# A change to a kernel

A Trainium2 kernel in raw Bass. Each change is traced through the code before it is run; then its result is given, and at the end why.

## The kernel

This version passes the check below. Parts that the changes do not touch are left out, as marked.

~~~python
from contextlib import ExitStack
import concourse.bass as bass
from concourse import mybir
ALU = mybir.AluOpType
ACT = mybir.ActivationFunctionType
AX = mybir.AxisListType
F32 = mybir.dt.float32
F32R = mybir.dt.float32r
BF16 = mybir.dt.bfloat16
U32 = mybir.dt.uint32
P = 128
D = 512
KD = D // P
ROUND = 12582912.0
LN_EPS = 1e-5
def at(count):
    return count + 1
class Phase(ExitStack):
# ... lines 19 to 21 left out
    def semaphore(self, name):
# ... lines 23 to 34 left out
class Pair:
    def __init__(self, ctx, nc, name, shape):
        self.hi = ctx.enter_context(nc.sbuf_tensor(name + "_hi", shape, F32R))
        self.lo = ctx.enter_context(nc.sbuf_tensor(name + "_lo", shape, F32R))
def f32(ap):
    return ap.bitcast(F32)
def matmul3(pe, out, w, x, first, last):
    pe.matmul(out, w[1], x[0], start=first, stop=False)
    pe.matmul(out, w[0], x[1], start=False, stop=False)
    return pe.matmul(out, w[0], x[0], start=False, stop=last)
def part(pair, *index):
    return pair.hi[index], pair.lo[index]
class Flow:
    def __init__(self, ctx, nc, name):
        self.mm = ctx.semaphore(name + "_product")
        self.hi = ctx.semaphore(name + "_hi_written")
        self.lo = ctx.semaphore(name + "_lo_written")
# ... lines 52 to 58 left out
def attention0(nc, banks, X, eps, ident, x_dram, ctx_dram, ctxT_dram, w_dram, B, S):
    T = B * S // P
    QT = S // P
    KT = 2 * QT
    SCALE = float(D) ** -0.5
    with Phase(nc) as ctx:
        def sb(name, shape, dt=F32):
            return ctx.enter_context(nc.sbuf_tensor("a0_" + name, shape, dt))
        def sem(name):
            return ctx.semaphore("a0_" + name)
        def pair(name, shape):
            return Pair(ctx, nc, "a0_" + name, shape)
        def flow(name):
            return Flow(ctx, nc, "a0_" + name)
        W = [pair(n, [P, KD, D]) for n in ("wq", "wk", "wv", "wo")]
        wq, wk, wv, wo = W
        wraw = [sb(f"wraw{j}", [P, KD, D]) for j in range(2)]
# ... lines 76 to 78 left out
        rstd = sb("rstd", [P, T])
# ... lines 80 to 83 left out
        V = pair("V", [P, KT, D])
# ... lines 85 to 88 left out
        oT = pair("oT", [P, KD, S])
        nmax = sb("nmax", [P, QT])
        den = sb("den", [P, QT])
        rden = sb("rden", [P, QT])
# ... lines 93 to 103 left out
        s_scores, s_nmax, s_exp, s_rden = sem("scores"), sem("nmax"), sem("exp"), sem("rden")
        s_proj, s_added = sem("projected"), sem("added")
# ... lines 106 to 128 left out
        def _(act):
# ... lines 130 to 135 left out
            with act.Fori(0, B) as i:
# ... lines 137 to 153 left out
                for t in range(QT):
                    act.wait_ge(s_nmax, at(i * QT + t + 1))
                    act.activation(probs[:, t, :], bank[t][:], ACT.Exp, bias=nmax[:, t:t + 1],
                                   accum_out=den[:, t:t + 1]).then_inc(s_exp, 1)
# ... lines 158 to 168 left out
        def _(dve):
# ... lines 170 to 177 left out
            with dve.Fori(0, B) as i:
# ... lines 179 to 186 left out
                for n, (f, dst, b0, scale) in enumerate(((q, qT, 2, SCALE), (k, kT, 4, 1.0))):
                    for m in range(2):
                        dve.wait_ge(f.hi, at(i * 2 + m + 1))
                        cols = slice(0, S) if n == 0 else slice(S, 2 * S)
# ... lines 191 to 214 left out
                for t in range(QT):
                    dve.wait_ge(s_proj, at(i * QT + t + 1))
                    dve.wait_ge(s_rden, at(i * QT + t + 1))
                    row = X[:, bass.ds(i * QT + t, 1), :]
# ... lines 219 to 278 left out
def bitlinear_weights(nc, banks, eps, ones, w_dram, wq, gamma):
    N = 3
    FR = w_dram[0].shape[1] * w_dram[0].shape[2]
    CH = 4
    C = FR // CH
    with Phase(nc) as ctx:
        def sb(name, shape, dt=F32):
            return ctx.enter_context(nc.sbuf_tensor("bw_" + name, shape, dt))
        def sem(name):
            return ctx.semaphore("bw_" + name)
# ... lines 289 to 296 left out
        s_sc, s_min, s_done = sem("scaled"), sem("min"), sem("ternary")
# ... lines 298 to 336 left out
def ffn0(nc, banks, X, eps, ident, ones, w_dram, b_dram, T):
    H = w_dram[0].shape[2]
    NH = H // 512
    KH = H // P
    with Phase(nc) as ctx:
        def sb(name, shape, dt=F32):
            return ctx.enter_context(nc.sbuf_tensor("f0_" + name, shape, dt))
        def sem(name):
            return ctx.semaphore("f0_" + name)
        wg, wv = (sb(n, [P, KD, H], BF16) for n in ("wg", "wv"))
        wo = sb("wo", [P, KH, D], BF16)
# ... lines 348 to 355 left out
        rstd = sb("rstd", [P, T])
# ... lines 357 to 375 left out
        xb, ob = banks[6][:].bitcast(BF16), banks[7]
# ... lines 377 to 383 left out
        s_g, s_gb, s_gs, s_v, s_vb, s_h = (sem(n) for n in ("gate", "gate_biased", "silu", "val", "val_biased", "h"))
        s_ah, s_ahc, s_rh, s_sh, s_so, s_hr, s_hq = (sem(n) for n in (
            "absmax_h", "absmax_h_clipped", "rh", "sh", "so", "h_rounded", "hq"))
        s_hT, s_hTc, s_out, s_added = sem("hqT_product"), sem("hqT_copied"), sem("out"), sem("added")
# ... lines 388 to 395 left out
        def _(pool):
# ... lines 397 to 399 left out
            def out_bias(t):
                pool.wait_ge(s_xn, at(t + 1))
                row = X[:, bass.ds(t, 1), :]
# ... lines 403 to 457 left out
        def _(dve):
# ... lines 459 to 483 left out
            def hidden(t):
                dve.wait_ge(s_sgv, at(2 * t + 2))
                for j in range(NH):
                    cols = slice(j * 512, (j + 1) * 512)
# ... lines 488 to 508 left out
            def add(t):
                dve.wait_ge(s_out, at(t + 1))
                dve.wait_ge(s_bo, at(t + 1))
                dve.wait_ge(s_so, at(t + 1))
                row = X[:, bass.ds(t, 1), :]
                dve.scalar_tensor_tensor(row, ob[:].rearrange("p (a n) -> p a n", a=1), so[:], row, ALU.mult,
                                         ALU.add).then_inc(s_added, 1)
# ... lines 516 to 576 left out
def keys_values1(nc, banks, X, eps, eps_rms, ident, ones, xT, ctxT_dram, wk_dram, wv_dram, bk_dram, bv_dram, qn_dram, kn_dram,
                 k_dram, v_dram, B, S, G):
    T = B * S // P
    QT = S // P
    HD = P
    with Phase(nc) as ctx:
        def sb(name, shape, dt=F32):
            return ctx.enter_context(nc.sbuf_tensor("kv_" + name, shape, dt))
        def sem(name):
            return ctx.semaphore("kv_" + name)
        wk, wv = (Pair(ctx, nc, "kv_" + n, [P, KD, D]) for n in ("wk", "wv"))
        wraw = sb("wraw", [P, KD, D])
        bk = sb("bk", [P, G])
# ... lines 590 to 593 left out
        std, rstd = sb("std", [P, T]), sb("rstd", [P, T])
# ... lines 595 to 597 left out
        kf, ksq, kstd, rk, kw = (sb(n, [P, G, S]) for n in ("kf", "ksq", "kstd", "rk", "kw"))
        vf = sb("vf", [P, QT, D])
        K = Pair(ctx, nc, "kv_K", [P, G, S])
        V = Pair(ctx, nc, "kv_V", [P, QT, D])
        tb, kb, sb2, vb = banks[0:2], banks[2:4], banks[4:6], banks[6:8]
        s_small, s_w, s_whi, s_wlo, s_wn = (sem(n) for n in ("small_loaded", "w_loaded", "w_hi", "w_lo", "norm_weight"))
        s_stats, s_mv, s_std, s_rstd = sem("stats"), sem("mean_var"), sem("std"), sem("rstd")
# ... lines 605 to 607 left out
        s_k, s_kf, s_ksq, s_sum, s_kstd, s_rk, s_kw = (sem(n) for n in (
            "k_product", "k_biased", "k_squared", "k_sum", "k_std", "k_rstd", "k_normed"))
        s_khi, s_klo, s_v, s_vf, s_vhi, s_vlo = (sem(n) for n in ("k_hi", "k_lo", "v_product", "v_biased", "v_hi", "v_lo"))
# ... lines 611 to 615 left out
        def _(sp):
            sp.dma_start(wraw[:], wk_dram).then_inc(s_w, 16)
            sp.dma_start(bk[:], bk_dram).then_inc(s_small, 16)
            sp.dma_start(qn[:], qn_dram).then_inc(s_small, 16)
            sp.dma_start(kn[:], kn_dram).then_inc(s_small, 16)
            sp.dma_start(bv[:], bv_dram.partition_broadcast(P)).then_inc(s_small, 16)
            sp.dma_start(cTraw[:], ctxT_dram[:, :, 0:S]).then_inc(s_c, 16)
            sp.wait_ge(s_wlo, at(1))
            sp.dma_start(wraw[:], wv_dram).then_inc(s_w, 16)
            with sp.Fori(0, B - 1) as i:
                sp.wait_ge(s_clo, at(i + 1))
                sp.dma_start(cTraw[:], ctxT_dram[:, :, bass.ds(i * S + S, S)]).then_inc(s_c, 16)
        @block.gpsimd
        def _(pool):
            with pool.Fori(0, B) as i:
                pool.wait_ge(s_klo, at(i + 1))
                for n, t in enumerate((K.hi, K.lo)):
                    pool.dma_start(k_dram[n][:, :, bass.ds(i * S, S)], f32(t[:])).then_inc(s_kst, 16)
                pool.wait_ge(s_vlo, at(i + 1))
                for n, t in enumerate((V.hi, V.lo)):
                    pool.dma_start(v_dram[n][:, bass.ds(i * QT, QT), :], f32(t[:])).then_inc(s_vst, 16)
# ... lines 637 to 640 left out
        def _(act):
            for j, w in enumerate((wk, wv)):
                act.wait_ge(s_w, at(16 * (j + 1)))
                act.activation(w.hi[:], wraw[:], ACT.Copy).then_inc(s_whi, 1)
                if j == 0:
                    act.wait_ge(s_mv, at(T))
                    act.activation(std[:], mv[:, :, 1], ACT.Sqrt, bias=eps[:]).then_inc(s_std, 1)
            act.wait_ge(s_small, at(64))
            with act.Fori(0, B) as i:
                act.wait_ge(s_c, at(i * 16 + 16))
                act.wait_ge(s_v, at(i * QT))
                act.activation(cT.hi[:], cTraw[:], ACT.Copy).then_inc(s_chi, 1)
                for g in range(G):
                    act.wait_ge(s_kf, at(i * G + g + 1))
                    act.activation(ksq[:, g, :], kf[:, g, :], ACT.Square).then_inc(s_ksq, 1)
                for t in range(QT):
                    act.wait_ge(tr.mm, at(i * QT + t + 1))
                    act.wait_ge(s_small, at(64))
                    act.activation(xT.hi[:, :, bass.ds(i * S + t * P, P)], tb[t][:].rearrange("p (k s) -> p k s", k=KD),
                                   ACT.Copy).then_inc(tr.hi, 1)
                for m in range(2):
                    act.wait_ge(s_sum, at(i * 2 + m + 1))
                    act.activation(kstd[:, 2 * m:2 * m + 2, :], sb2[m][:].rearrange("p (k s) -> p k s", k=2),
                                   ACT.Sqrt, bias=eps_rms[:], scale=1.0 / HD).then_inc(s_kstd, 1)
                act.wait_ge(s_vf, at(i * QT + QT))
                act.wait_ge(s_stored, at(i))
                act.activation(V.hi[:], vf[:], ACT.Copy).then_inc(s_vhi, 1)
                act.wait_ge(s_kw, at(i + 1))
                act.activation(K.hi[:], kw[:], ACT.Copy).then_inc(s_khi, 1)
        @block.vector
        def _(dve):
            layernorm_stats(dve, (s_stats, s_mv), X, stats, mv, T)
            dve.wait_ge(s_std, at(1))
            dve.reciprocal(rstd[:], std[:]).then_inc(s_rstd, 1)
            for j, w in enumerate((wk, wv)):
                dve.wait_ge(s_whi, at(j + 1))
                dve.tensor_tensor(w.lo[:], wraw[:], f32(w.hi[:]), ALU.subtract).then_inc(s_wlo, 1)
            dve.wait_ge(s_rstd, at(1))
            dve.wait_ge(s_small, at(64))
            dve.tensor_tensor(wn[:], qn[:], kn[:], ALU.mult).then_inc(s_wn, 1)
            dve.wait_ge(s_wn, at(1))
            with dve.Fori(0, B) as i:
                dve.wait_ge(s_chi, at(i + 1))
                dve.tensor_tensor(cT.lo[:], cTraw[:], f32(cT.hi[:]), ALU.subtract).then_inc(s_clo, 1)
                for t in range(QT):
                    col = bass.ds(i * QT + t, 1)
                    dve.tensor_scalar(xn[:, t:t + 1, :], X[:, col, :], mv[:, col, 0], rstd[:, col],
                                      ALU.subtract, ALU.mult).then_inc(s_xn, 1)
                for g in range(G):
                    dve.wait_ge(s_k, at(i * 2 + g // 2 + 1))
                    dve.wait_ge(s_kw, at(i))
                    dve.tensor_scalar(kf[:, g, :], kb[g // 2][:, (g % 2) * S:(g % 2 + 1) * S], bk[:, g:g + 1], None,
                                      ALU.add).then_inc(s_kf, 1)
                for t in range(QT):
                    dve.wait_ge(tr.hi, at(i * QT + t + 1))
                    cols = bass.ds(i * S + t * P, P)
                    dve.tensor_tensor(xT.lo[:, :, cols], tb[t][:].rearrange("p (k s) -> p k s", k=KD),
                                      f32(xT.hi[:, :, cols]), ALU.subtract).then_inc(tr.lo, 1)
                for t in range(QT):
                    dve.wait_ge(s_v, at(i * QT + t + 1))
                    dve.wait_ge(s_vlo, at(i))
                    dve.tensor_tensor(vf[:, t, :], vb[t][:], bv[:], ALU.add).then_inc(s_vf, 1)
                dve.wait_ge(s_kstd, at(i * 2 + 2))
                dve.reciprocal(rk[:], kstd[:]).then_inc(s_rk, 1)
                dve.wait_ge(s_rk, at(i + 1))
                dve.wait_ge(s_kf, at(i * G + G))
                dve.wait_ge(s_klo, at(i))
                dve.scalar_tensor_tensor(kw[:], kf[:], wn[:], rk[:], ALU.mult, ALU.mult).then_inc(s_kw, 1)
                dve.wait_ge(s_vhi, at(i + 1))
                dve.wait_ge(s_stored, at(i))
                dve.tensor_tensor(V.lo[:], vf[:], f32(V.hi[:]), ALU.subtract).then_inc(s_vlo, 1)
                dve.wait_ge(s_khi, at(i + 1))
                dve.tensor_tensor(K.lo[:], kw[:], f32(K.hi[:]), ALU.subtract).then_inc(s_klo, 1)
        @block.tensor
        def _(pe):
            with pe.Fori(0, B) as i:
                pe.wait_ge(s_wlo, at(1))
                pe.wait_ge(s_clo, at(i + 1))
                pe.wait_ge(s_kf, at(i * G))
                for g in range(G):
                    for c in range(KD):
                        last = matmul3(pe, kb[g // 2][:, (g % 2) * S:(g % 2 + 1) * S],
                                       part(wk, slice(None), c, slice(g * P, (g + 1) * P)),
                                       part(cT, slice(None), c), c == 0, c == KD - 1)
                    if g % 2:
                        last.then_inc(s_k, 1)
                for t in range(QT):
                    pe.wait_ge(s_xn, at(i * QT + t + 1))
                    for c in range(KD):
                        last = pe.transpose(tb[t][:, c * P:(c + 1) * P], xn[:, t, c * P:(c + 1) * P], ident[:])
                    last.then_inc(tr.mm, 1)
                pe.wait_ge(s_wlo, at(2))
                for t in range(QT):
                    pe.wait_ge(s_vf, at(i * QT + t))
                    for c in range(KD):
                        last = matmul3(pe, vb[t][:], part(cT, slice(None), c, slice(t * P, (t + 1) * P)),
                                       part(wv, slice(None), c), c == 0, c == KD - 1)
                    last.then_inc(s_v, 1)
                for m in range(2):
                    pe.wait_ge(s_ksq, at(i * G + 2 * m + 2))
                    pe.matmul(sb2[m][:], ones[:], ksq[:, 2 * m:2 * m + 2, :].rearrange("p k s -> p (k s)"),
                              start=True, stop=True).then_inc(s_sum, 1)
def attention1(nc, banks, X, ident, ones, xT, mask_dram, wq_dram, wo_dram, bq_dram, k_dram, v_dram, B, S, G):
    QT = S // P
    NB = 2
    C = NB * S
    NC = B // NB
    HG = 4
    CT = C // P
    U = NC * HG
    HD = P
    RMS_EPS = 1e-6
    with Phase(nc) as ctx:
        def sb(name, shape, dt=F32):
            return ctx.enter_context(nc.sbuf_tensor("a1_" + name, shape, dt))
        def sem(name):
            return ctx.semaphore("a1_" + name)
        def pair(name, shape):
            return Pair(ctx, nc, "a1_" + name, shape)
        wq, wo = pair("wq", [P, KD, HG * HD]), pair("wo", [P, HG, D])
        wraw = sb("wraw", [P, KD, D])
        bq = sb("bq", [P, G * HG])
        bqg = sb("bqg", [P, HG])
# ... lines 764 to 771 stand in the diff
        ssq = sb("ssq", [P, HG, CT])
        mhalf = sb("mhalf", [P, CT])
        rq = sb("rq", [P, HG, CT])
        nmax, den, rden = (sb(n, [P, 2, CT]) for n in ("nmax", "den", "rden"))
        qb, scb, ptb, ob, ssb = banks[0:2], banks[2:4], banks[4:6], banks[6], banks[7]
        s_small, s_const, s_bqg = sem("small_loaded"), sem("constants"), sem("group_bias")
        s_wload = ctx.queue_semaphore("a1_w_loaded")
        s_wqhi, s_wqlo, s_wohi, s_wolo = sem("wq_hi"), sem("wq_lo"), sem("wo_hi"), sem("wo_lo")
        s_k, s_v = sem("K_loaded"), sem("V_loaded")
        fq, ft, fo = (Flow(ctx, nc, "a1_" + n) for n in ("q", "pT", "oT"))
        s_sq, s_ssq, s_ssqc, s_rq = sem("q_squared"), sem("q_sum"), sem("q_sum_copied"), sem("q_rstd")
        s_sc, s_masked, s_nmax, s_exp, s_rden, s_p = (sem(n) for n in (
            "scores", "masked", "nmax", "exp", "rden", "probs"))
        s_out, s_added = sem("out"), sem("added")
        ctx.start()
        block = ctx.enter_context(nc.Block())
        @block.sync
# ... lines 789 to 818 stand in the diff
                pool.wait_ge(s_wqlo, at(g + 1))
                pool.dma_start(wraw[:], wo_dram[:, bass.ds(g * HG, HG), :]).then_inc(s_wload, 16)
            def wo_lo(g, more):
                pool.wait_ge(s_wohi, at(g + 1))
                pool.tensor_tensor(wo.lo[:], wraw[:], f32(wo.hi[:]), ALU.subtract).then_inc(s_wolo, 1)
                if more:
# ... lines 825 to 843 stand in the diff
        @block.scalar
        def _(act):
            def wq_hi(g):
                act.wait_ge(s_wload, g * 32 + 16)
                act.wait_ge(fq.mm, at(g * U))
                act.wait_ge(fq.lo, at(g * U))
                act.activation(wq.hi[:], wraw[:], ACT.Copy).then_inc(s_wqhi, 1)
                act.activation(bqg[:], bq[:, bass.ds(g * HG, HG)], ACT.Copy).then_inc(s_bqg, 1)
            def wo_hi(g):
# ... lines 853 to 1087 stand in the diff
def router(nc, banks, X, eps, ident, xT, combine, rw_dram, sdb_dram, T, E):
    TOP = 2
    with Phase(nc) as ctx:
        def sb(name, shape, dt=F32):
            return ctx.enter_context(nc.sbuf_tensor("r_" + name, shape, dt))
        def sem(name):
            return ctx.semaphore("r_" + name)
        rw = sb("rw", [P, KD, E])
        sdb = sb("sdb", [P, D])
        stats = sb("stats", [P, T, 6])
        mv = sb("mv", [P, T, 2])
        std, rstd = sb("std", [P, T]), sb("rstd", [P, T])
        xn = [sb(f"xn{j}", [P, D]) for j in range(2)]
        xt = [sb(f"xt{j}", [P, KD, P]) for j in range(2)]
        logits = sb("logits", [P, T, E])
        nmax = sb("nmax", [P, T])
        ex = sb("ex", [P, T, E])
        top = sb("top", [P, T, 8])
        topi = sb("topi", [P, T, 8], U32)
        atf = sb("atf", [P, T, 8])
        expert = sb("expert", [P, E])
        hot = sb("hot", [P, T, TOP, E])
        tsum, rsum = sb("tsum", [P, T]), sb("rsum", [P, T])
        tb, lb = banks[0:2], banks[2:4]
        s_ld, s_const = sem("loaded"), sem("constants")
        s_stats, s_mv, s_std, s_rstd = sem("stats"), sem("mean_var"), sem("std"), sem("rstd")
        s_xn, s_bias, s_tr, s_xt, s_hi, s_lo = (sem(n) for n in ("xn", "bias_added", "transposed", "xt", "xT_hi", "xT_lo"))
        s_log, s_logc, s_nmax, s_sub, s_exp, s_top, s_at = (sem(n) for n in (
            "logits", "logits_copied", "nmax", "sub", "exp", "top", "at"))
        s_atf, s_sum, s_rsum, s_hot, s_comb = (sem(n) for n in ("atf", "sum", "rsum", "hot", "combine"))
        ctx.start()
        block = ctx.enter_context(nc.Block())
        @block.sync
        def _(sp):
            sp.dma_start(rw[:], rw_dram).then_inc(s_ld, 16)
            sp.dma_start(sdb[:], sdb_dram.partition_broadcast(P)).then_inc(s_ld, 16)
        @block.gpsimd
        def _(pool):
            pool.iota(expert[:], pattern=[[1, E]], base=0, channel_multiplier=0,
                      allow_small_or_imprecise_dtypes=True).then_inc(s_const, 1)
            pool.memset(combine[:, :, E:], 1.0).then_inc(s_const, 1)
            pool.wait_ge(s_ld, at(32))
            with pool.Fori(0, T) as t:
                pool.wait_ge(s_xn, at(t + 1))
                row = X[:, bass.ds(t, 1), :]
                pool.tensor_tensor(row, row, sdb[:].rearrange("p (a n) -> p a n", a=1), ALU.add).then_inc(s_bias, 1)
        @block.scalar
        def _(act):
            act.wait_ge(s_mv, at(T))
            act.activation(std[:], mv[:, :, 1], ACT.Sqrt, bias=eps[:]).then_inc(s_std, 1)
            with act.Fori(0, T // 2) as i:
                for j in range(2):
                    act.wait_ge(s_tr, at(i * 2 + j + 1))
                    act.wait_ge(s_log, at(i * 2))
                    act.wait_ge(s_lo, at(i * 2))
                    act.activation(xt[j][:], tb[j][:].rearrange("p (k s) -> p k s", k=KD), ACT.Copy).then_inc(s_xt, 1)
                    act.wait_ge(s_xt, at(i * 2 + j + 1))
                    act.wait_ge(s_std, at(1))
                    act.activation(xT.hi[:, :, bass.ds(i * 2 * P + j * P, P)], xt[j][:], ACT.Copy).then_inc(s_hi, 1)
            act.wait_ge(s_sub, at(1))
            act.activation(ex[:], logits[:], ACT.Exp).then_inc(s_exp, 1)
        @block.vector
        def _(dve):
            layernorm_stats(dve, (s_stats, s_mv), X, stats, mv, T)
            dve.wait_ge(s_std, at(1))
            dve.reciprocal(rstd[:], std[:]).then_inc(s_rstd, 1)
            dve.wait_ge(s_rstd, at(1))
            def norm(t, j, first=False):
                col = bass.ds(t, 1)
                if not first:
                    dve.wait_ge(s_tr, at(t - 1))
                dve.tensor_scalar(xn[j][:].rearrange("p (a n) -> p a n", a=1), X[:, col, :], mv[:, col, 0], rstd[:, col],
                                  ALU.subtract, ALU.mult).then_inc(s_xn, 1)
            def rest(t, j):
                dve.wait_ge(s_hi, at(t + 1))
                cols = bass.ds(t * P, P)
                dve.tensor_tensor(xT.lo[:, :, cols], xt[j][:], f32(xT.hi[:, :, cols]), ALU.subtract).then_inc(s_lo, 1)
                dve.wait_ge(s_log, at(t + 1))
                dve.tensor_copy(logits[:, bass.ds(t, 1), :], lb[j][:, 0:E].rearrange("p (a n) -> p a n", a=1))\
# ... lines 1167 to 1169 left out
            with dve.Fori(0, T // 2 - 1) as i:
# ... lines 1171 to 1176 left out
            dve.tensor_reduce(nmax[:], logits[:], AX.X, ALU.max).then_inc(s_nmax, 1)
            dve.wait_ge(s_nmax, at(1))
            dve.tensor_tensor(logits[:], logits[:], nmax[:].unsqueeze(2).broadcast_to([P, T, E]),
                              ALU.subtract).then_inc(s_sub, 1)
            dve.wait_ge(s_exp, at(1))
# ... lines 1182 to 1188 left out
            dve.tensor_tensor(tsum[:], top[:, :, 0], top[:, :, 1], ALU.add).then_inc(s_sum, 1)
            dve.wait_ge(s_sum, at(1))
            dve.reciprocal(rsum[:], tsum[:]).then_inc(s_rsum, 1)
# ... lines 1192 to 1197 left out
            dve.tensor_tensor(hot[:, :, 0, :], hot[:, :, 0, :], hot[:, :, 1, :], ALU.add).then_inc(s_hot, 1)
            dve.wait_ge(s_hot, at(3))
            dve.tensor_tensor(hot[:, :, 0, :], hot[:, :, 0, :], ex[:], ALU.mult).then_inc(s_hot, 1)
            dve.wait_ge(s_hot, at(4))
            dve.wait_ge(s_rsum, at(1))
            dve.tensor_tensor(combine[:, :, 0:E], hot[:, :, 0, :], rsum[:].unsqueeze(2).broadcast_to([P, T, E]),
                              ALU.mult).then_inc(s_comb, 1)
        @block.tensor
        def _(pe):
            pe.wait_ge(s_ld, at(32))
            with pe.Fori(0, T // 2) as i:
                for j in range(2):
# ... lines 1210 to 1212 left out
                    for c in range(KD):
                        last = pe.transpose(tb[j][:, c * P:(c + 1) * P], xn[j][:, c * P:(c + 1) * P], ident[:])
# ... lines 1215 to 1222 left out
def experts(nc, banks, X, xT, combine, gw_dram, uw_dram, dw_dram, gb_dram, ub_dram, T, E, I):
    C = 512
    NC = T * P // C
    CT = C // P
    MT = [(m, min(P, I - m)) for m in range(0, I, P)]
    M = len(MT)
    with Phase(nc) as ctx:
        def sb(name, shape, dt=F32):
            return ctx.enter_context(nc.sbuf_tensor("e_" + name, shape, dt))
        def sem(name):
            return ctx.semaphore("e_" + name)
# ... lines 1234 to 1239 left out
        sg = [sb(f"sg{j}", [P, C]) for j in range(2)]
        hf = [sb(f"hf{j}", [P, C]) for j in range(2)]
        h = Pair(ctx, nc, "e_h", [P, M, C])
        gb, ub, yb = banks[0:2], banks[2:4], banks[4:8]
        s_small, s_raw, s_whi, s_wlo, s_be, s_ce = (sem(n) for n in (
# ... lines 1245 to 1247 left out
        W = 2 * NC
# ... lines 1249 to 1253 left out
        def _(sp):
            sp.dma_start(gbias[:], gb_dram).then_inc(s_small, 16)
            sp.dma_start(ubias[:], ub_dram).then_inc(s_small, 16)
            with sp.Fori(0, E) as e:
                sp.wait_ge(s_wlo, at(e * 3))
                sp.wait_ge(s_small, at(32))
                one = bass.ds(e, 1)
# ... lines 1261 to 1268 left out
        def _(pool):
            with pool.Fori(0, E // 2) as i:
                for j in range(2):
                    e = i * 2 + j
                    for n, (w, raw) in enumerate(((wg, graw), (wu, uraw), (wd, draw))):
                        pool.wait_ge(s_whi, at(e * 3 + n + 1))
                        if n < 2:
                            ins = pool.tensor_tensor(w[j].lo[:], raw[:], f32(w[j].hi[:]), ALU.subtract)
                        else:
                            pool.tensor_tensor(w[j].lo[:, 0:full, :], raw[:, 0:full, :], f32(w[j].hi[:, 0:full, :]),
                                               ALU.subtract)
# ... lines 1280 to 1323 left out
        def _(dve):
            par = [0]
            def add(w, c, j):
                for t in range(CT):
                    dve.wait_ge(s_y, at(w * CT + t + 1))
                    row = X[:, c * CT + t, :]
                    dve.scalar_tensor_tensor(row, yb[t][:], ce[:, j, c * CT + t:c * CT + t + 1], row, ALU.mult,
                                             ALU.add).then_inc(s_add, 1)
# ... lines 1332 to 1351 left out
        def _(pe):
            par = [0]
            def unit(w, c, j):
                cols = slice(c * C, (c + 1) * C)
# ... lines 1356 to 1379 left out
def program(nc, a, out, stop=4, start=0):
    B, S, _ = a["x"].shape
    T = B * S // P
    with ExitStack() as ctx:
        X = ctx.enter_context(nc.sbuf_tensor("X", [P, T, D], F32))
        eps = ctx.enter_context(nc.sbuf_tensor("eps", [P, 1], F32))
        ident = ctx.enter_context(nc.sbuf_tensor("ident", [P, P], F32))
        eps_rms = ctx.enter_context(nc.sbuf_tensor("eps_rms", [P, 1], F32))
        ones = ctx.enter_context(nc.sbuf_tensor("ones", [P, P], F32))
        banks = [ctx.enter_context(nc.psum_tensor(f"bank{j}", [P, 512], F32)) for j in range(8)]
        s_const = ctx.enter_context(nc.semaphore("constants"))
        s_out = ctx.enter_context(nc.semaphore("stored"))
# ... lines 1392 to 1414 left out
        if start < 3 and stop >= 3:
            G = 4
            k_dram = [nc.dram_tensor(f"K_{n}", (P, G, B * S), F32, kind="Internal").ap() for n in ("hi", "lo")]
            v_dram = [nc.dram_tensor(f"V_{n}", (P, T, D), F32, kind="Internal").ap() for n in ("hi", "lo")]
# ... lines 1419 to 1422 left out
                attention1(nc, banks, X, ident, ones, xT, a["mask"].rearrange("(t p) s -> p t s", p=P), ktile(a["Wq"]),
                           ktile(a["Wo"]), a["bqT"], k_dram, v_dram, B, S, G)
# ... lines 1425 to 1437 left out
def _layout(inputs):
# ... lines 1439 to 1441 left out
    E, _, I = g("L1_ffn_gate_w").shape
# ... lines 1443 to 1445 left out
    def bias(n):
# ... lines 1447 to 1478 left out
~~~

## The check

Each version is built for the chip and then run in the instruction-level simulator with its race detector on. The run must end, and the outputs must be finite and agree with the reference within bounds. A version can fail by a data race, a semaphore race, a deadlock, NaN or inf, wrong values, a read of memory that it has not written, or a refusal by the build. The simulator fills memory that was never written with NaN and refuses most reads of bytes that still belong to an earlier tile.

## Change 1, to the kernel above

~~~diff
--- before.py
+++ after.py
@@ -764,8 +764,8 @@
         mask = sb("mask", [P, QT, S])
         q = [pair(f"q{j}", [P, C]) for j in range(2)]
         sq = [sb(f"sq{j}", [P, C]) for j in range(2)]
-        K = pair("K", [P, C])
-        V = pair("V", [P, CT, HD])
+        K = [pair(f"K{j}", [P, C]) for j in range(2)]
+        V = [pair(f"V{j}", [P, CT, HD]) for j in range(2)]
         sc = [sb(f"scores{j}", [P, CT, S]) for j in range(2)]
         pT = [pair(f"pT{b}", [P, QT, S]) for b in range(NB)]
         oT = pair("oT", [P, HG, C])
@@ -789,30 +789,35 @@
         def _(sp):
             sp.dma_start(bq[:], bq_dram).then_inc(s_small, 16)
             sp.dma_start(mask[:], mask_dram).then_inc(s_small, 16)
-            def load(g, c):
-                n = g * NC + c
+            def load(g, c, wait=None):
                 cols = slice(c * C, (c + 1) * C)
-                sp.wait_ge(s_sc, at(n * HG))
-                sp.wait_ge(s_small, at(32))
-                for m, t in enumerate((K.hi, K.lo)):
+                if wait is not None:
+                    sp.wait_ge(s_sc, at(wait))
+                    sp.wait_ge(s_small, at(32))
+                for m, t in enumerate((K[c % 2].hi, K[c % 2].lo)):
                     sp.dma_start(f32(t[:]).rearrange("p (a n) -> p a n", a=1), k_dram[m][:, bass.ds(g, 1), cols]).then_inc(s_k, 16)
-                sp.wait_ge(fo.mm, at(n * HG))
-                sp.wait_ge(s_small, at(32))
-                for m, t in enumerate((V.hi, V.lo)):
+                if wait is not None:
+                    sp.wait_ge(fo.mm, at(wait))
+                    sp.wait_ge(s_small, at(32))
+                for m, t in enumerate((V[c % 2].hi, V[c % 2].lo)):
                     sp.dma_start(f32(t[:]), v_dram[m][:, c * CT:(c + 1) * CT, bass.ds(g * HD, HD)]).then_inc(s_v, 16)
-            with sp.Fori(0, G) as g:
+            load(0, 0)
+            def group(g, more):
                 for c in range(NC):
-                    load(g, c)
+                    last = c == NC - 1
+                    if not last or more:
+                        load(g + 1 if last else g, (c + 1) % NC, (g * NC + c) * HG)
+            with sp.Fori(0, G - 1) as g:
+                group(g, True)
+            group(G - 1, False)
         @block.gpsimd
         def _(pool):
-            def load(w, s_free, n):
-                pool.dma_start(wraw[:], w).then_inc(s_wload, 16)
             pool.dma_start(wraw[:], wq_dram[:, :, 0:HG * HD]).then_inc(s_wload, 16)
             pool.memset(mhalf[:], -0.5).then_inc(s_const, 1)
             pool.wait_ge(s_const, at(1))
             def rstd(u, h):
                 pool.wait_ge(s_ssqc, at(u + 1))
-                pool.tensor_tensor(rq[:, h, :], ssq[:, h, :], mhalf[:], ALU.pow).then_inc(s_rq, 1)
+                pool.tensor_tensor(rq[:, h % HG, :], ssq[:, h % HG, :], mhalf[:], ALU.pow).then_inc(s_rq, 1)
             def wq_lo(g):
                 pool.wait_ge(s_wqhi, at(g + 1))
                 pool.tensor_tensor(wq.lo[:], wraw[:], f32(wq.hi[:]), ALU.subtract).then_inc(s_wqlo, 1)
@@ -825,19 +830,16 @@
                     pool.wait_ge(s_wolo, at(g + 1))
                     pool.dma_start(wraw[:], wq_dram[:, :, bass.ds((g + 1) * HG * HD, HG * HD)]).then_inc(s_wload, 16)
             def group(g, more):
-                for c in range(NC):
-                    u = g * U + c * HG
-                    rstd(u + 1, 1)
-                    if c == 0:
+                for i in range(U):
+                    if i + 2 < U or more:
+                        rstd(g * U + i + 2, i + 2)
+                    if i == 0:
                         wo_lo(g, more)
-                    rstd(u + 2, 2)
-                    rstd(u + 3, 3)
-                    if c == NC - 1 and more:
+                    if i == U - 4 and more:
                         wq_lo(g + 1)
-                    if c < NC - 1 or more:
-                        rstd(u + 4, 0)
             wq_lo(0)
             rstd(0, 0)
+            rstd(1, 1)
             with pool.Fori(0, G - 1) as g:
                 group(g, True)
             group(G - 1, False)
@@ -853,235 +855,214 @@
                 act.wait_ge(s_wload, g * 32 + 32)
                 act.wait_ge(s_out, at(g * NC * CT))
                 act.activation(wo.hi[:], wraw[:], ACT.Copy).then_inc(s_wohi, 1)
-            def queries(u, g, h, first=False):
+            def queries(u, g, i, first=False):
                 act.wait_ge(fq.mm, at(u + 1))
                 if not first:
                     act.wait_ge(s_ssq, at(u - 1))
                 act.wait_ge(s_bqg, at(g + 1))
-                b = bqg[:, h:h + 1]
-                act.activation(sq[h % 2][:], qb[h % 2][:], ACT.Square, bias=b).then_inc(s_sq, 1)
-                act.activation(q[h % 2].hi[:], qb[h % 2][:], ACT.Identity, bias=b).then_inc(fq.hi, 1)
-            def exp(u, h):
+                b = bqg[:, i % HG:i % HG + 1]
+                act.activation(sq[i % 2][:], qb[i % 2][:], ACT.Square, bias=b).then_inc(s_sq, 1)
+                act.activation(q[i % 2].hi[:], qb[i % 2][:], ACT.Identity, bias=b).then_inc(fq.hi, 1)
+            def exp(u, i):
                 for t in range(CT):
                     act.wait_ge(s_nmax, at(u * NB + t // QT + 1))
-                    if t == 0:
-                        act.wait_ge(s_rden, at(u * 1))
-                    row = sc[h % 2][:, t, :]
-                    act.activation(row, row, ACT.Exp, bias=nmax[:, h % 2, t:t + 1],
-                                   accum_out=den[:, h % 2, t:t + 1]).then_inc(s_exp, 1)
+                    row = sc[i % 2][:, t, :]
+                    act.activation(row, row, ACT.Exp, bias=nmax[:, i % 2, t:t + 1],
+                                   accum_out=den[:, i % 2, t:t + 1]).then_inc(s_exp, 1)
             def transposed(u):
                 for b in range(NB):
                     act.wait_ge(ft.mm, at(u * NB + b + 1))
                     act.activation(pT[b].hi[:], ptb[b][:].rearrange("p (k s) -> p k s", k=QT), ACT.Copy).then_inc(ft.hi, 1)
-            def output(u, n, h):
+            def output(u, n, i):
                 act.wait_ge(fo.mm, at(u + 1))
-                if h == 0:
+                if i % HG == 0:
                     act.wait_ge(s_out, at(n * CT))
-                act.activation(oT.hi[:, h, :], ob[:], ACT.Copy).then_inc(fo.hi, 1)
+                act.activation(oT.hi[:, i % HG, :], ob[:], ACT.Copy).then_inc(fo.hi, 1)
             def group(g, more):
-                for c in range(NC):
-                    u, n = g * U + c * HG, g * NC + c
-                    exp(u, 0)
-                    if c == 0:
+                for i in range(U):
+                    u, n = g * U + i, g * NC + i // HG
+                    transposed(u)
+                    if i + 1 < U or more:
+                        exp(u + 1, i + 1)
+                    if i + 3 < U or more:
+                        queries(u + 3, g + (i + 3) // U, i + 3)
+                    if i == 0:
                         wo_hi(g)
-                    queries(u + 2, g, 2)
-                    exp(u + 1, 1)
-                    transposed(u)
-                    output(u, n, 0)
-                    queries(u + 3, g, 3)
-                    if c == NC - 1 and more:
+                    if i == U - 4 and more:
                         wq_hi(g + 1)
-                    exp(u + 2, 2)
-                    transposed(u + 1)
-                    output(u + 1, n, 1)
-                    exp(u + 3, 3)
-                    transposed(u + 2)
-                    output(u + 2, n, 2)
-                    last = c == NC - 1
-                    if not last or more:
-                        queries(u + 4, g + 1 if last else g, 0)
-                    transposed(u + 3)
-                    output(u + 3, n, 3)
-                    if not last or more:
-                        queries(u + 5, g + 1 if last else g, 1)
+                    output(u, n, i)
             act.wait_ge(s_small, at(32))
             wq_hi(0)
             queries(0, 0, 0, True)
             queries(1, 0, 1, True)
+            exp(0, 0)
+            queries(2, 0, 2)
             with act.Fori(0, G - 1) as g:
                 group(g, True)
             group(G - 1, False)
         @block.vector
         def _(dve):
-            def queries(u, g, h):
+            def queries(u, i):
                 dve.wait_ge(fq.hi, at(u + 1))
-                dve.scalar_tensor_tensor(q[h % 2].lo[:], qb[h % 2][:], bqg[:, h:h + 1],
-                                         f32(q[h % 2].hi[:]), ALU.add, ALU.subtract).then_inc(fq.lo, 1)
-            def square_sums(u, h):
+                dve.scalar_tensor_tensor(q[i % 2].lo[:], qb[i % 2][:], bqg[:, i % HG:i % HG + 1],
+                                         f32(q[i % 2].hi[:]), ALU.add, ALU.subtract).then_inc(fq.lo, 1)
+            def square_sums(u, i):
                 dve.wait_ge(s_ssq, at(u + 1))
-                dve.tensor_scalar(ssq[:, h, :], ssb[:, 0:CT], HD * RMS_EPS, None, ALU.add).then_inc(s_ssqc, 1)
-            def scores(u, h):
+                dve.tensor_scalar(ssq[:, i % HG, :], ssb[:, 0:CT], HD * RMS_EPS, None, ALU.add).then_inc(s_ssqc, 1)
+            def scores(u, i):
                 dve.wait_ge(s_rq, at(u + 1))
+                dve.wait_ge(s_sc, at(u + 1))
                 for b in range(NB):
-                    dve.wait_ge(s_sc, at(u * 1 + 1))
                     for t in range(QT):
-                        i = b * QT + t
-                        dve.scalar_tensor_tensor(sc[h % 2][:, i, :], scb[b][:, t * S:(t + 1) * S], rq[:, h, i:i + 1],
-                                                 mask[:, t, :], ALU.mult, ALU.add).then_inc(s_masked, 1)
+                        r = b * QT + t
+                        dve.scalar_tensor_tensor(sc[i % 2][:, r, :], scb[b][:, t * S:(t + 1) * S],
+                                                 rq[:, i % HG, r:r + 1], mask[:, t, :], ALU.mult,
+                                                 ALU.add).then_inc(s_masked, 1)
+            def maxima(u, i):
                 for b in range(NB):
                     dve.wait_ge(s_masked, at(u * CT + QT * (b + 1)))
-                    dve.tensor_reduce(nmax[:, h % 2, b * QT:(b + 1) * QT], sc[h % 2][:, b * QT:(b + 1) * QT, :], AX.X,
+                    dve.tensor_reduce(nmax[:, i % 2, b * QT:(b + 1) * QT], sc[i % 2][:, b * QT:(b + 1) * QT, :], AX.X,
                                       ALU.max, negate=True).then_inc(s_nmax, 1)
-            def normalise(u, h):
+            def normalise(u, i):
                 dve.wait_ge(s_exp, at(u * CT + CT))
-                dve.reciprocal(rden[:, h % 2, :], den[:, h % 2, :]).then_inc(s_rden, 1)
+                dve.reciprocal(rden[:, i % 2, :], den[:, i % 2, :]).then_inc(s_rden, 1)
                 dve.wait_ge(s_rden, at(u + 1))
                 for t in range(CT):
-                    row = sc[h % 2][:, t, :]
-                    dve.tensor_scalar(row, row, rden[:, h % 2, t:t + 1], None, ALU.mult).then_inc(s_p, 1)
+                    row = sc[i % 2][:, t, :]
+                    dve.tensor_scalar(row, row, rden[:, i % 2, t:t + 1], None, ALU.mult).then_inc(s_p, 1)
             def transposed(u):
                 for b in range(NB):
                     dve.wait_ge(ft.hi, at(u * NB + b + 1))
                     dve.tensor_tensor(pT[b].lo[:], ptb[b][:].rearrange("p (k s) -> p k s", k=QT), f32(pT[b].hi[:]),
                                       ALU.subtract).then_inc(ft.lo, 1)
-            def output(u, h):
+            def output(u, i):
                 dve.wait_ge(fo.hi, at(u + 1))
-                dve.tensor_tensor(oT.lo[:, h, :], ob[:], f32(oT.hi[:, h, :]), ALU.subtract).then_inc(fo.lo, 1)
+                dve.tensor_tensor(oT.lo[:, i % HG, :], ob[:], f32(oT.hi[:, i % HG, :]), ALU.subtract).then_inc(fo.lo, 1)
             def add(n, c):
                 for t in range(CT):
                     dve.wait_ge(s_out, at(n * CT + t + 1))
                     row = X[:, c * CT + t, :]
-                    dve.tensor_tensor(row, row, scb[t % 2][:], ALU.add).then_inc(s_added, 1)
+                    dve.tensor_tensor(row, row, ptb[t % 2][:], ALU.add).then_inc(s_added, 1)
             def group(g, more):
-                for c in range(NC):
-                    u, n = g * U + c * HG, g * NC + c
-                    last = c == NC - 1
-                    square_sums(u + 1, 1)
-                    scores(u, 0)
-                    queries(u + 2, g, 2)
-                    normalise(u, 0)
-                    scores(u + 1, 1)
+                for i in range(U):
+                    u, n = g * U + i, g * NC + i // HG
+                    if i + 2 < U or more:
+                        square_sums(u + 2, i + 2)
                     transposed(u)
-                    output(u, 0)
-                    normalise(u + 1, 1)
-                    square_sums(u + 2, 2)
-                    queries(u + 3, g, 3)
-                    scores(u + 2, 2)
-                    transposed(u + 1)
-                    output(u + 1, 1)
-                    normalise(u + 2, 2)
-                    square_sums(u + 3, 3)
-                    scores(u + 3, 3)
-                    transposed(u + 2)
-                    output(u + 2, 2)
-                    normalise(u + 3, 3)
-                    if not last or more:
-                        queries(u + 4, g + 1 if last else g, 0)
-                    transposed(u + 3)
-                    output(u + 3, 3)
-                    if not last or more:
-                        square_sums(u + 4, 0)
-                        queries(u + 5, g + 1 if last else g, 1)
-                    add(n, c)
+                    if i + 1 < U or more:
+                        normalise(u + 1, i + 1)
+                    if i + 2 < U or more:
+                        scores(u + 2, i + 2)
+                    if i + 3 < U or more:
+                        queries(u + 3, i + 3)
+                    if i + 2 < U or more:
+                        maxima(u + 2, i + 2)
+                    output(u, i)
+                    if i % HG == HG - 1:
+                        add(n, i // HG)
             dve.wait_ge(s_small, at(32))
-            queries(0, 0, 0)
+            queries(0, 0)
+            queries(1, 1)
             square_sums(0, 0)
-            queries(1, 0, 1)
+            scores(0, 0)
+            maxima(0, 0)
+            queries(2, 2)
+            square_sums(1, 1)
+            scores(1, 1)
+            maxima(1, 1)
+            normalise(0, 0)
             with dve.Fori(0, G - 1) as g:
                 group(g, True)
             group(G - 1, False)
         @block.tensor
         def _(pe):
-            def queries(u, g, c, h, first=False):
+            def queries(u, g, i, first=False):
+                c, h = i // HG % NC, i % HG
                 if c == 0 and h == 0:
                     pe.wait_ge(s_wqlo, at(g + 1))
                 if not first:
                     pe.wait_ge(fq.lo, at(u - 1))
                 for k in range(KD):
-                    last = matmul3(pe, qb[h % 2][:], part(wq, slice(None), k, slice(h * HD, (h + 1) * HD)),
+                    last = matmul3(pe, qb[i % 2][:], part(wq, slice(None), k, slice(h * HD, (h + 1) * HD)),
                                    part(xT, slice(None), k, slice(c * C, (c + 1) * C)), k == 0, k == KD - 1)
                 last.then_inc(fq.mm, 1)
-            def square_sums(u, h):
+            def square_sums(u, i):
                 pe.wait_ge(s_sq, at(u + 1))
                 pe.wait_ge(s_ssqc, at(u))
                 for t in range(CT):
-                    last = pe.matmul(ssb[:, t:t + 1], sq[h % 2][:, t * P:(t + 1) * P], ones[:, 0:1], start=True,
+                    last = pe.matmul(ssb[:, t:t + 1], sq[i % 2][:, t * P:(t + 1) * P], ones[:, 0:1], start=True,
                                      stop=True)
                 last.then_inc(s_ssq, 1)
-            def scores(u, n, h):
+            def scores(u, n, i):
+                c = i // HG % NC
                 pe.wait_ge(fq.lo, at(u + 1))
                 pe.wait_ge(s_masked, at(u * CT))
-                if h == 0:
-                    pe.wait_ge(s_added, at(n * CT))
+                if i % HG == 0:
                     pe.wait_ge(s_k, at(n * 32 + 32))
                 for b in range(NB):
                     for t in range(QT):
-                        i = b * QT + t
+                        r = b * QT + t
                         last = matmul3(pe, scb[b][:, t * S:(t + 1) * S],
-                                       part(q[h % 2], slice(None), slice(i * P, (i + 1) * P)),
-                                       part(K, slice(None), slice(b * S, (b + 1) * S)), True, True)
+                                       part(q[i % 2], slice(None), slice(r * P, (r + 1) * P)),
+                                       part(K[c % 2], slice(None), slice(b * S, (b + 1) * S)), True, True)
                 last.then_inc(s_sc, 1)
-            def transposed(u, h):
+            def transposed(u, n, i):
+                if i % HG == 0:
+                    pe.wait_ge(s_added, at(n * CT))
                 for b in range(NB):
                     for t in range(QT):
-                        i = b * QT + t
-                        pe.wait_ge(s_p, at(u * CT + i + 1))
+                        r = b * QT + t
+                        pe.wait_ge(s_p, at(u * CT + r + 1))
                         for k in range(QT):
                             last = pe.transpose(ptb[b][:, k * S + t * P:k * S + (t + 1) * P],
-                                                sc[h % 2][:, i, k * P:(k + 1) * P], ident[:])
+                                                sc[i % 2][:, r, k * P:(k + 1) * P], ident[:])
                     last.then_inc(ft.mm, 1)
-            def output(u, n, h):
-                if h == 0:
+            def output(u, n, i):
+                v = V[i // HG % 2]
+                if i % HG == 0:
                     pe.wait_ge(s_v, at(n * 32 + 32))
                 pe.wait_ge(fo.lo, at(u))
                 for b in range(NB):
                     pe.wait_ge(ft.lo, at(u * NB + b + 1))
                     for k in range(QT):
-                        last = matmul3(pe, ob[:, b * S:(b + 1) * S], part(V, slice(None), b * QT + k),
+                        last = matmul3(pe, ob[:, b * S:(b + 1) * S], part(v, slice(None), b * QT + k),
                                        part(pT[b], slice(None), k), k == 0, k == QT - 1)
                 last.then_inc(fo.mm, 1)
             def project(u, n):
-                pe.wait_ge(fo.lo, at(u + 4))
-                pe.wait_ge(s_masked, at(u * CT + 4 * CT))
-                for t in range(CT):
-                    pe.wait_ge(s_added, at(n * CT + max(t - 1, 0)))
-                    for k in range(HG):
-                        last = matmul3(pe, scb[t % 2][:], part(oT, slice(None), k, slice(t * P, (t + 1) * P)),
-                                       part(wo, slice(None), k), k == 0, k == HG - 1)
-                    last.then_inc(s_out, 1)
+                pe.wait_ge(fo.lo, at(u))
+                for t0 in range(0, CT, 2):
+                    for heads in (range(HG - 1), range(HG - 1, HG)):
+                        for t in (t0, t0 + 1):
+                            if t0:
+                                pe.wait_ge(s_added, at(n * CT + t - 1))
+                            pe.wait_ge(fo.lo, at(u + (1 if HG - 1 in heads else 0)))
+                            for k in heads:
+                                last = matmul3(pe, ptb[t % 2][:], part(oT, slice(None), k, slice(t * P, (t + 1) * P)),
+                                               part(wo, slice(None), k), k == 0, k == HG - 1)
+                            if HG - 1 in heads:
+                                last.then_inc(s_out, 1)
             def group(g, more):
-                for c in range(NC):
-                    u, n = g * U + c * HG, g * NC + c
-                    last = c == NC - 1
-                    g2, c2 = (g + 1, 0) if last else (g, c + 1)
-                    square_sums(u + 1, 1)
-                    scores(u, n, 0)
-                    queries(u + 2, g, c, 2)
-                    scores(u + 1, n, 1)
-                    transposed(u, 0)
-                    output(u, n, 0)
-                    square_sums(u + 2, 2)
-                    queries(u + 3, g, c, 3)
-                    scores(u + 2, n, 2)
-                    transposed(u + 1, 1)
-                    output(u + 1, n, 1)
-                    square_sums(u + 3, 3)
-                    scores(u + 3, n, 3)
-                    transposed(u + 2, 2)
-                    output(u + 2, n, 2)
-                    if not last or more:
-                        queries(u + 4, g2, c2, 0)
-                    transposed(u + 3, 3)
-                    output(u + 3, n, 3)
-                    if not last or more:
-                        square_sums(u + 4, 0)
-                        queries(u + 5, g2, c2, 1)
-                    if c == 0:
-                        pe.wait_ge(s_wolo, at(g + 1))
-                    project(u, n)
-            queries(0, 0, 0, 0, True)
-            queries(1, 0, 0, 1, True)
+                for i in range(U):
+                    u, n = g * U + i, g * NC + i // HG
+                    transposed(u, n, i)
+                    if i + 2 < U or more:
+                        square_sums(u + 2, i + 2)
+                    if i + 3 < U or more:
+                        queries(u + 3, g + (i + 3) // U, i + 3)
+                    if i + 2 < U or more:
+                        scores(u + 2, g * NC + (i + 2) // HG, i + 2)
+                    output(u, n, i)
+                    if i % HG == HG - 1:
+                        if i == HG - 1:
+                            pe.wait_ge(s_wolo, at(g + 1))
+                        project(u, n)
+            queries(0, 0, 0, True)
+            queries(1, 0, 1, True)
             square_sums(0, 0)
+            scores(0, 0, 0)
+            queries(2, 0, 2)
+            square_sums(1, 1)
+            scores(1, 0, 1)
             with pe.Fori(0, G - 1) as g:
                 group(g, True)
             group(G - 1, False)
~~~

### Trace

1. Hunks in order.
- Buffers: `K` and `V` become lists of two pairs, indexed by chunk parity.
- `sync`: `load(g, c, wait)` prefetches one chunk ahead, with one unguarded `load(0, 0)`. It touches `s_k`, `s_v`, `s_sc`, `fo.mm` and `s_small`.
- `gpsimd`: `rstd` runs two units ahead; `rq` and `ssq` are indexed by `h % HG`; `wq_lo`/`wo_lo` are re-placed.
- `scalar`: a per-unit loop; the `s_rden` wait in `exp` is gone.
- `vector`: `scores` is split from `maxima`; `add` reads `ptb` instead of `scb`.
- `tensor`: the pipeline runs two or three units ahead; `project` writes `ptb` in two head ranges; the `s_added` wait moves to `transposed`.

2. Sizes. The slice `(g % 2) * S:(g % 2 + 1) * S` of a 512-column bank suggests S = 256, so QT = 2, C = 512, CT = 4, HG = 4, G = 4. `K` grows by 4 KiB and `V` by 4 KiB per partition. B is not printed, so the total cannot be formed. Parity indexing also needs NC = B // 2 to be even across a group boundary; that too rests on an unseen size.

3. K/V slot reuse. In trip (g, c), with n = g*NC + c, chunk n+1 goes to the slot of chunk n-1. The guards are `sp.wait_ge(s_sc, at(wait))` and `sp.wait_ge(fo.mm, at(wait))` with `wait = n*HG`. Units 0 to n*HG-1 are those of chunks up to n-1. With NC even, `K[c % 2]` and `V[i // HG % 2]` name those slots, and matmuls complete in program order. Overwriting a slot still being read is excluded.

4. Do the counts on `s_k` identify the loads? Each chunk adds 2 x 16. PE waits `pe.wait_ge(s_k, at(n * 32 + 32))`. At the start, `load(0, 0)` issues K[0].hi and K[0].lo (16 each on `s_k`) and V[0] (32 on `s_v`), with no wait. The first trip is `load(0, 1, 0)` for NC > 1. `s_sc >= at(0)` holds with no scores done, and `s_small >= at(32)` says only that `bq` and `mask` have landed. K[1].hi and K[1].lo are then issued on the same `s_k`. Nothing on that queue waits for K[0].

5. So four DMAs can be in flight on `s_k` when `scores(0, 0, 0)` waits for 32 increments. K[0].hi with K[1].hi gives 32; so do partial counts of all four. Could queue order save it? The Trainium skill's DMA page says that completion is not FIFO per issuing engine. It also says that two DMAs in flight sharing one semaphore let a wait pass on the later one's increments, and it asks for one semaphore per in-flight slot. The wait does not prove K[0].lo written.

6. The same holds on `s_v`: V[1] is issued after `fo.mm >= at(0)`, already true, while `output(0, ...)` waits for 32. In a middle trip, load n+1 needs the scores and outputs of chunk n-1, which prove loads up to n-1 only; load n may still be in flight. The removed guard waited `s_sc >= n*HG` before load n, so load n-1 had been consumed and only one chunk was outstanding. This ordering is lost.

7. `sc` and softmax buffers. DVE `scores(u+2)` overwrites `sc[i % 2]`, which PE `transposed(u)` reads. It waits `s_sc >= u+3`, and PE issues `scores(u+2)` after `transposed(u)`; order holds. For `den`, `exp(u+2)` waits on `s_nmax` of u+2, which DVE produces after `normalise(u)`, whose reciprocal was waited on through `s_rden`. The dropped wait in `exp` is therefore covered. `nmax` of u is overwritten after `normalise(u+1)` saw `s_exp`.

8. PSUM. `scores(u+2)` waits `s_masked >= (u+2)*CT`, so `scb` is free. `project` writes `ptb` after `output(u)` waited for `ft.lo` of both banks. For t = 2 and 3 it waits `s_added` of n*CT+1 and n*CT+2, the adds of t = 0 and 1. The two open accumulation groups lie in different banks. The next chunk's `transposed` waits `s_added >= n*CT`. `qb` is guarded by `fq.lo >= u-1`, `ssb` by `s_ssqc`, `ob` by `fo.lo >= u`. No collision found.

9. Other operand lifetimes. `q[i % 2].hi` for u+3 waits `fq.mm`, and PE issues `queries(u+3)` after `scores(u+1)`. `sq` waits `s_ssq`. `pT.hi` waits `ft.mm` of u, issued after `output(u-1)`. `oT.hi` waits `s_out >= n*CT` at head 0. `project` reads heads 0 to 2 at `fo.lo >= u` and head 3 at u+1. `rq[h % HG]` is rewritten four units later, after `maxima` has waited `s_masked` for the earlier user.

10. Is there a cycle? Prelude: PE does queries 0 and 1, sums 0, scores 0, then queries 2, which needs only `fq.lo` of unit 0. ACT does `exp(0, 0)` and then queries 2; DVE has finished `maxima(0, 0)` before its own `queries(2, 2)`. PE sums 1 and scores 1 follow, then DVE `normalise(0, 0)` feeds PE `transposed` of unit 0. In trip i, ACT needs `nmax` of u+1, produced a trip earlier. PE's `queries` comes before its `scores`.

11. Group boundary. At i = U-4, ACT `wq_hi(g+1)` needs `fq.mm` and `fq.lo` at (g+1)*U. The queries of index U-1 run in that same trip before it on ACT, and DVE reaches them without needing the later ACT work. PE needs `s_wqlo` for the next group at i = U-3, after Pool's `wq_lo`. This closes without a cycle.

12. Weighing. The compute pipeline is ordered throughout. The fault is the prefetch: `s_k >= at(32)` and `s_v >= at(32)` can be met by the increments of chunk 0 or chunk 1, from the first trip on. The most likely report is a semaphore race at the first K wait. A data race on K[0] is the other face of the same fault. A pass would need the check to treat one queue's DMA completions as ordered, which the Trainium skill denies.

Verdict before the run: it fails with a semaphore race (chance of passing: 21 in 100).

### Result

The version failed with a semaphore race.

~~~text
SemaphoreRace: PE (I-4516) waits for semaphore $110 a1_K_loaded >= 33, which can be met by SP (I-2155) (incremented it to 17), SP (I-2156) (incremented it to 33) and also by SP (I-2178) (incremented it to 49), SP (I-2179) (incremented it to 65): on hardware the wait may pass after either.
~~~

## Trying a fix

Steps 4 and 5 found it: PE's wait for `a1_K_loaded` >= 33 is `at(32)`. SP's I-2155 and I-2156 load `K[0]` (17, 33); I-2178 and I-2179 load `K[1]` (49, 65). Step 6 covers `s_v`. Each load must first see its predecessor landed.

~~~diff
--- before.py
+++ after.py
@@ -794,4 +794,5 @@
                 if wait is not None:
                     sp.wait_ge(s_sc, at(wait))
+                    sp.wait_ge(s_k, at(wait * (32 // HG) + 32))
                     sp.wait_ge(s_small, at(32))
                 for m, t in enumerate((K[c % 2].hi, K[c % 2].lo)):
@@ -799,4 +800,5 @@
                 if wait is not None:
                     sp.wait_ge(fo.mm, at(wait))
+                    sp.wait_ge(s_v, at(wait * (32 // HG) + 32))
                     sp.wait_ge(s_small, at(32))
                 for m, t in enumerate((V[c % 2].hi, V[c % 2].lo)):
~~~

With `wait = n * HG`, the new counts are `n * 32 + 32`, exactly the increments through chunk n. SP issues chunk n+1 only after them, so its increments follow those that PE counted, while the prefetch and both slots stay. The awaited DMAs are already issued, so no cycle arises. The remaining risk is a second fault in the reordered pipeline that the first hid; the trace found none. Chance of passing: 84 in 100.

The patched version passed the check.

The run confirms that waits on `s_k` and `s_v` before the next chunk's loads remove the race, and no second fault showed; the patched version was not run on a chip. "Each load must first see its predecessor landed" is too strong: by the rule below, a semaphore per slot would also do. So the patch cures the fault with more order than a semaphore per slot would need, giving up the overlap of two chunks' K loads, or V loads. The V wait was not tested alone.

## Why change 1 failed

The deciding rule is that an increment which a wait did not count is safe if it is ordered after the wait, or after the increments that the wait counted. The prefetched loads had neither order. The Trainium skill's DMA page gives the chip's side: completion is not FIFO per issuing engine. Before the change, `sp.wait_ge(s_sc, at(n * HG))` stood before load n, and PE raises `s_sc` only after its own K wait. On a chip PE could therefore read K before it has all landed; neither version was run on one.

The trace in hindsight. Steps 4 and 5 decided it, and they hold. The result settles that the simulator does not treat these loads' increments of `s_k`, all from one SP queue, as ordered. Step 6's V fault has the same shape, but the message names only K; the patched version guards both. Step 2 assumed S = 256 and left NC's parity unseen; the patched version's load counts do not rest on that parity, though its slot indexing does. Steps 7 to 11 found the compute pipeline ordered; the patched version keeps it and passes in the simulator.

To carry over. When a single load buffer becomes a prefetched pair, check whether the wait before load n+1 proves load n landed; if not, a completion semaphore shared by both slots can be met by the wrong slot's DMAs.
